# Deeper weight prefetch, deferred first-block weight splits, and a re-timed handover between the two layers

A Trainium2 kernel in Tile, reviewed for correctness before it was run.

## The reference

~~~python
import numpy as np
import jax
import jax.numpy as jnp
def _softmax(x, axis=-1):
    return jax.nn.softmax(x, axis=axis)
def _gelu(x):
    return jax.nn.gelu(x, approximate=True)
def _silu(x):
    return jax.nn.silu(x)
def _sigmoid(x):
    return jax.nn.sigmoid(x)
def _layernorm(x, axis=-1, eps=1e-5):
    m = jnp.mean(x, axis=axis, keepdims=True)
    v = jnp.var(x, axis=axis, keepdims=True)
    return (x - m) / jnp.sqrt(v + eps)
def _scatter_add(tgt, idx, src, axis=0):
    return tgt.at[idx].add(src)
def _segment_sum(src, seg, n):
    return jax.ops.segment_sum(src, seg, n)
kernel_name = 'mk_adj_resnorm_d2_adj_64_36567a'
def setup_inputs(seed: int = 0):
    np.random.seed(seed)
    _w = jnp.asarray
    def _rec_inputs():
        import jax
        import jax.numpy as jnp
        _gk = jax.random.key(seed)
        x = -0.0002928 + 1 * jax.random.normal(jax.random.fold_in(_gk, 1), (8, 2048, 64), jnp.float32)
        _w = (1.0 + jnp.arange(2048, dtype=jnp.float32)) ** -0.5
        _w = _w / _w.mean()
        _pij = jnp.clip(0.00390625 * _w[:, None] * _w[None, :], 0.0, 1.0)
        _a = jax.random.uniform(jax.random.fold_in(_gk, 2), (2048, 2048)) < _pij
        _a = jnp.logical_or(_a, jnp.swapaxes(_a, -1, -2))
        _a = jnp.logical_or(_a, jnp.eye(2048, dtype=bool))
        _af = _a.astype(jnp.float32)
        _af = _af / jnp.maximum(_af.sum(-1, keepdims=True), 1.0)
        adj = _af
        return x, adj
    x, adj = _rec_inputs()
    def _L0_gnn_setup():
        import jax, jax.numpy as jnp
        import numpy as np
        key = jax.random.key(seed)
        ks = jax.random.split(key, 5)
        B, N, IN, OUT, K, D = (32, 2048, 64, 64, 3, 16)
        x = jax.random.normal(ks[0], (B, N, IN), dtype=jnp.float32)
        A = jax.random.uniform(ks[1], (N, N), dtype=jnp.float32)
        A = A / jnp.sum(A, axis=-1, keepdims=True)
        embedding = jax.random.normal(ks[2], (N, D), dtype=jnp.float32) * 0.3
        weight = jax.random.normal(ks[3], (D, K, IN, OUT), dtype=jnp.float32) * 0.1
        bias = jax.random.normal(ks[4], (D, OUT), dtype=jnp.float32) * 0.1
        return {'x': x, 'A': A, 'embedding': embedding, 'weight': weight, 'bias': bias}
    _L0_gnn_all = _L0_gnn_setup()
    _L0_gnn_in = {k: v for k, v in _L0_gnn_all.items() if k in ('embedding', 'weight', 'bias', )}
    del _L0_gnn_all
    def _L1_gnn_setup():
        import jax, jax.numpy as jnp
        import numpy as np
        CHEB_K = 3
        EMBED_DIM = 16
        DIM_IN = 64
        DIM_OUT = 64
        key = jax.random.key(seed)
        k1, k2, k3, k4, k5 = jax.random.split(key, 5)
        B, N, C, D = (32, 2048, DIM_IN, EMBED_DIM)
        x = jax.random.normal(k1, (B, N, C), dtype=jnp.float32)
        node_embeddings = jax.random.normal(k2, (N, D), dtype=jnp.float32)
        lap = jax.random.normal(k3, (N, N), dtype=jnp.float32) / jnp.sqrt(jnp.float32(N))
        weights_pool = jax.random.normal(k4, (D, CHEB_K + 1, C, DIM_OUT), dtype=jnp.float32) * 0.05
        bias_pool = jax.random.normal(k5, (D, DIM_OUT), dtype=jnp.float32) * 0.05
        return {'x': x, 'node_embeddings': node_embeddings, 'lap': lap, 'weights_pool': weights_pool, 'bias_pool': bias_pool}
    _L1_gnn_all = _L1_gnn_setup()
    _L1_gnn_in = {k: v for k, v in _L1_gnn_all.items() if k in ('node_embeddings', 'weights_pool', 'bias_pool', )}
    del _L1_gnn_all
    return {
        "x": x,
        "adj": adj,
        "L0_gnn_embedding": _L0_gnn_in["embedding"],
        "L0_gnn_weight": _L0_gnn_in["weight"],
        "L0_gnn_bias": _L0_gnn_in["bias"],
        "L1_gnn_node_embeddings": _L1_gnn_in["node_embeddings"],
        "L1_gnn_weights_pool": _L1_gnn_in["weights_pool"],
        "L1_gnn_bias_pool": _L1_gnn_in["bias_pool"],
    }
def reference(x, adj, L0_gnn_embedding, L0_gnn_weight, L0_gnn_bias, L1_gnn_node_embeddings, L1_gnn_weights_pool, L1_gnn_bias_pool):
    import jax
    import jax.numpy as jnp
    def _L0_gnn_ref(x, A, embedding, weight, bias):
        import jax, jax.numpy as jnp
        import numpy as np
        K = weight.shape[1]
        N = A.shape[-2]
        w = jnp.einsum('nd,dkio->nkio', embedding, weight)
        b = jnp.einsum('nd,do->no', embedding, bias)
        As = [jnp.eye(N, dtype=x.dtype)]
        if K > 1:
            As.append(A)
        for _ in range(2, K):
            As.append(2.0 * (A @ As[-1]) - As[-2])
        A_stack = jnp.stack(As, 0)
        x_g = jnp.einsum('knm,bmc->bnkc', A_stack, x)
        out = jnp.einsum('bnki,nkio->bno', x_g, w)
        return out + b
    def _L1_gnn_ref(x, node_embeddings, lap, weights_pool, bias_pool):
        import jax, jax.numpy as jnp
        import numpy as np
        CHEB_K = 3
        EMBED_DIM = 16
        DIM_IN = 64
        DIM_OUT = 64
        N = node_embeddings.shape[0]
        support_set = [jnp.eye(N, dtype=x.dtype), lap]
        for _ in range(2, CHEB_K):
            support_set.append(2.0 * lap @ support_set[-1] - support_set[-2])
        apt = jax.nn.softmax(jax.nn.relu(node_embeddings @ node_embeddings.T), axis=1)
        support_set.append(apt)
        supports = jnp.stack(support_set, axis=0)
        weights = jnp.einsum('nd,dkio->nkio', node_embeddings, weights_pool)
        bias = node_embeddings @ bias_pool
        x_g = jnp.einsum('knm,bmc->bknc', supports, x)
        x_g = jnp.transpose(x_g, (0, 2, 1, 3))
        out = jnp.einsum('bnki,nkio->bno', x_g, weights) + bias
        return out
    x = _layernorm(x + _L0_gnn_ref(x, adj, L0_gnn_embedding, L0_gnn_weight, L0_gnn_bias), axis=-1)
    x = _layernorm(x + _L1_gnn_ref(x, L1_gnn_node_embeddings, adj, L1_gnn_weights_pool, L1_gnn_bias_pool), axis=-1)
    return x
~~~

## The kernel before

This version passed the check below.

~~~python
from contextlib import ExitStack
import concourse.bass as bass
import concourse.tile as tile
from concourse import mybir
from concourse.masks import make_identity
from concourse._compat import with_exitstack
F32 = mybir.dt.float32
F32R = mybir.dt.float32r
AF = mybir.ActivationFunctionType
ALU = mybir.AluOpType
AX = mybir.AxisListType
P = 128
N = 2048
B = 8
C = 64
D = 16
NJ = N // P
BC = B * C
NB = 256
NBLK = N // NB
SB = NB // P
BQ = BC // P
GROUPS = NB * B // P
LN_EPS = 1e-5
V0 = C // 2
V1 = C // 4
class Pinned:
    def __init__(self, tc, engine):
        self._tc, self._engine = tc, engine
    def __getattr__(self, name):
        f = getattr(self._engine, name)
        def call(*args, **kwargs):
            return self._tc.keep_in_program_order(f(*args, **kwargs))
        return call
@with_exitstack
def two_graph_layers(ctx: ExitStack, tc: tile.TileContext, x, x_t, adj_b, layers, out):
    nc = tc.nc
    PSUM = bass.MemoryType.PSUM
    pe, dve, act, pool = (Pinned(tc, e) for e in (nc.tensor, nc.vector, nc.scalar, nc.gpsimd))
    sp = Pinned(tc, nc.sync)
    const = ctx.enter_context(tc.tile_pool(name="const", bufs=1))
    feat = ctx.enter_context(tc.tile_pool(name="feat", bufs=1))
    stream = ctx.enter_context(tc.tile_pool(name="stream", bufs=4))
    wgt = ctx.enter_context(tc.tile_pool(name="wgt", bufs=1))
    two = ctx.enter_context(tc.tile_pool(name="two", bufs=2))
    one = ctx.enter_context(tc.tile_pool(name="one", bufs=1))
    four = ctx.enter_context(tc.tile_pool(name="four", bufs=4))
    small = ctx.enter_context(tc.tile_pool(name="small", bufs=2))
    dram = ctx.enter_context(tc.tile_pool(name="dram", bufs=1, space=bass.MemoryType.DRAM))
    ps_acc = ctx.enter_context(tc.tile_pool(name="ps_acc", bufs=2, space=PSUM))
    ps_big = ctx.enter_context(tc.tile_pool(name="ps_big", bufs=2, space=PSUM))
    def heads(t):
        return t.rearrange("p (b c) -> p b c", b=B)
    def big(name):
        return ps_big.tile([P, 2, 512], F32, tag="big", name=name)
    def copy(i, dst, src, scale=None):
        if i % 2:
            act.activation(dst, src, AF.Copy, scale=scale or 1.0)
        elif scale:
            dve.tensor_scalar(dst, src, scale, None, op0=ALU.mult)
        else:
            dve.tensor_copy(dst, src)
    X = [None] * NJ
    u_all = feat.tile([P, NJ, BC], F32, tag="u", name="u")
    U = [u_all[:, j, :] for j in range(NJ)]
    def new_x(j):
        X[j] = feat.tile([P, BC], F32, tag=f"x{j}", name=f"x{j}")
        return X[j]
    for j in range(NJ):
        act.dma_start(out=new_x(j), in_=x[j * P:(j + 1) * P, :])
    def halves(a, h, lo):
        dve.tensor_copy(h, a)
        dve.tensor_tensor(lo, a, h.bitcast(F32), op=ALU.subtract)
        return h.bitcast(F32), lo.bitcast(F32)
    raw = []
    for li, (emb_t, _, _, bias) in enumerate(layers):
        e = two.tile([P, NB], F32, tag="acc", name="eraw")
        pool.dma_start(out=e, in_=emb_t.rearrange("d (c n) -> (d c) n", c=NBLK))
        b = four.tile([D, C], F32, tag="f2k", name="braw")
        pool.dma_start(out=b, in_=bias)
        raw.append((e, b))
    ident = const.tile([P, P], F32, tag="ident", name="ident")
    make_identity(nc, ident)
    w_room = wgt.tile([P, NB * C], F32, tag="w", name="w")
    eps = const.tile([P, 1], F32, tag="eps", name="eps")
    nc.vector.memset(eps, LN_EPS)
    mask = const.tile([P, 4], F32, tag="mask", name="mask")
    e01 = [const.tile([P, 2, NB], F32R, tag=f"e01{i}", name=f"e01{i}") for i in range(2)]
    es = [const.tile([P, NB], F32R, tag=f"es{i}", name=f"es{i}") for i in range(2)]
    bst = [const.tile([P, C], F32R, tag=f"bst{i}", name=f"bst{i}") for i in range(2)]
    s1 = const.tile([P, N], F32R, tag="s1", name="s1")
    for t in (*e01, *bst, *es, s1):
        nc.gpsimd.memset(t.bitcast(F32), 0.0)
    cst = const.tile([P, NJ], F32, tag="cst", name="cst")
    inv = const.tile([P, NJ], F32, tag="inv", name="inv")
    estk = []
    for li, (e, b) in enumerate(raw):
        hl = one.tile([P, 2, NB], F32R, tag="sq", name="hl")
        eh = halves(e, hl[:, 0, :], hl[:, 1, :])
        hb = four.tile([D, 2, C], F32R, tag="f2k", name="hb")
        bh = halves(b, hb[:, 0, :], hb[:, 1, :])
        ed = dram.tile([4 * D, N], F32, tag=f"ed{li}", name=f"ed{li}")
        for q in range(4):
            pool.dma_start(out=ed[q * D:(q + 1) * D, :].rearrange("d (c n) -> (d c) n", c=NBLK), in_=eh[q % 2])
            pool.dma_start(out=bst[li][q * D:(q + 1) * D, :].bitcast(F32), in_=bh[q // 2])
        estk.append(ed)
    dve.tensor_reduce(mask, ident.rearrange("p (q n b) -> p n q b", q=4, n=4), AX.XY, ALU.add)
    wd = {k: [dram.tile([P, 8, P], F32, tag=f"wd{k}{c}", name=f"wd{k[0]}{k[1]}{c}") for c in range(v // 8)]
          for k, v in {(0, 0): V0, (0, 1): V1, (1, 0): V0, (1, 1): V0}.items()}
    raw_weights = {}
    def load_weights(li, kk, c, room=None):
        part = slice(8 * c, 8 * c + 8)
        a = room[0] if room else one.tile([P, 8, P], F32, tag="wraw", name="wraw")
        act.dma_start(out=a, in_=layers[li][1][kk][:, part, :])
        third = None
        if kk == 0:
            third = room[1] if room else one.tile([P, 8, C], F32, tag="wthird", name="wthird")
            act.dma_start(out=third, in_=layers[li][2][:, part, :])
        raw_weights[li, kk, c] = a, third
    def split_weights(li, kk, c, room=None):
        a, third = raw_weights.pop((li, kk, c))
        if kk == 0:
            dve.tensor_tensor(a[:, :, 0:C], a[:, :, 0:C], third, op=ALU.subtract)
        s = one.tile([P, 8, P], F32R, tag="wsplit", name="wsplit") if room is None else room
        dve.tensor_copy(s, a)
        for r in (32, 96):
            dve.tensor_tensor(s[r:r + 32, :, :], a[r:r + 32, :, :], s[r:r + 32, :, :].bitcast(F32),
                              op=ALU.subtract)
        pool.dma_start(out=wd[li, kk][c], in_=s.bitcast(F32))
        return s
    bxd = {(li, j): dram.tile([NB * B, C], F32, tag=f"bx{li}{j}", name=f"bx{li}{j}")
           for li in range(2) for j in range(NBLK)}
    pd = {(li, j): dram.tile([P, GROUPS * C], F32, tag=f"pd{li}{j}", name=f"pd{li}{j}")
          for li in range(2) for j in range(NBLK)}
    x1d = [dram.tile([NB * B, C], F32, tag=f"x1d{j}", name=f"x1d{j}") for j in range(NBLK)]
    cd = [dram.tile([2, SB, P], F32, tag=f"cd{j}", name=f"cd{j}") for j in range(NBLK)]
    def rows_of(t):
        return t.rearrange("(s p) o -> p s o", p=P)
    def load_s1():
        for q in range(4):
            pool.dma_start(out=s1[q * D:(q + 1) * D, :].bitcast(F32), in_=estk[1][(q // 2) * D:(q // 2 + 1) * D, :])
    class Ahead:
        def __init__(self, bufs, new, load, order):
            self.bufs, self.new, self.load = bufs, new, load
            self.order, self.ready = list(order), []
        def next(self):
            while len(self.ready) < self.bufs and self.order:
                t = self.new()
                self.load(t, self.order.pop(0))
                self.ready.append(t)
            return self.ready.pop(0)
    adj = Ahead(4, lambda: stream.tile([P, 4, NB], F32, tag="a", name="a"),
                lambda t, jm: sp.dma_start(out=t, in_=adj_b[jm[0]][:, jm[1]:jm[1] + 4, :]),
                [(j, m) for _ in range(4) for j in range(NBLK) for m in range(0, NJ, 4)])
    wst = Ahead(2, lambda: two.tile([P, 8, P], F32R, tag="wst", name="wst"),
                lambda t, c: sp.dma_start(out=t.bitcast(F32), in_=c),
                [wd[k][c] for k in ((0, 0), (0, 1), (1, 0), (1, 1)) for _ in range(NBLK)
                 for c in range((V1 if k == (0, 1) else V0) // 8)])
    class Stage:
        def __init__(self, n, li, kk, j):
            self.n, self.li, self.kk, self.j = n, li, kk, j
            self.half = (li, kk) == (0, 1)
            self.units = C // 2 if self.half else C
            self.e01 = e01[n % 2]
            self.t = None
        def load_e(self):
            cols = slice(self.j * NB, (self.j + 1) * NB)
            for h in range(2):
                pool.dma_start(out=self.e01[64 * h:64 * h + 64, h, :].bitcast(F32), in_=estk[self.li][:, cols])
            if self.half:
                pool.dma_start(out=es[self.j % 2][0:4 * D, :].bitcast(F32), in_=estk[1][:, cols])
            if (self.li, self.kk) == (1, 1):
                self.c = two.tile([P, 2, NB], F32, tag="c", name="c")
                pool.dma_start(out=self.c, in_=cd[self.j].rearrange("k s p -> k (s p)").partition_broadcast(P))
        def load_acc(self):
            self.acc = two.tile([P, GROUPS, C], F32, tag="acc", name="acc")
            if self.kk == 0:
                pool.dma_start(out=self.acc, in_=rows_of(bxd[self.li, self.j]))
            else:
                sp.dma_start(out=self.acc, in_=pd[self.li, self.j].rearrange("p (s o) -> p s o", o=C))
        def features(self):
            if self.t is None:
                self.t = two.tile([P, NB, B], F32, tag="t", name="t")
            return self.t
        def load_xt(self):
            t = self.features()
            pool.dma_start(out=t[0:C, :, :], in_=x_t[:, self.j * NB:(self.j + 1) * NB, :])
        def bias(self):
            ps = big("pb")
            for s in range(SB):
                pe.matmul(ps[:, s, 0:C], self.e01[:, 0, s * P:(s + 1) * P], bst[self.li], start=True, stop=True)
            for s in range(SB):
                j = SB * self.j + s
                bx = four.tile([P, BC], F32, tag="f2k", name="bx")
                dve.tensor_tensor(heads(bx), heads(X[j]), ps[:, s, None, 0:C].to_broadcast([P, B, C]), op=ALU.add)
                rows = bxd[self.li, self.j].rearrange("(n b) o -> n b o", b=B)[s * P:(s + 1) * P]
                pool.dma_start(out=rows, in_=heads(bx))
        def weights(self, g):
            if g % 4 == 0:
                self.ws = wst.next()
            if g == 0:
                self.w = w_room[:, 0:NB * self.units].rearrange("p (n o) -> p n o", n=NB)
            ps = big("pw")
            psv = ps.rearrange("p a (u n) -> p (a u) n", n=NB)
            for i in range(4):
                pe.matmul(psv[:, i, :], self.ws[:, 2 * (g % 4) + i // 2, :], self.e01[:, i % 2, :],
                          start=True, stop=True)
            copy(g, self.w[:, :, 4 * g:4 * g + 4], psv.rearrange("p u n -> p n u"))
        def apply(self, c):
            ps = big("po")
            s0 = 4 * c
            t = self.t.rearrange("p n b -> p (n b)")
            for s in range(4):
                for q in range(4):
                    n0 = (s0 + s) * 16 + 4 * q
                    rows, nodes = slice(n0 * B, n0 * B + 32), slice(n0, n0 + 4)
                    if self.half:
                        for h in range(2):
                            r = slice(64 * h, 64 * h + 64)
                            pe.matmul(ps[32 * q:32 * q + 32, h, s * P:(s + 1) * P], t[r, rows],
                                      self.w[r, nodes, :].rearrange("p n o -> p (n o)"), start=True, stop=True)
                    else:
                        psv = ps.rearrange("p a (s x) -> p (a s) x", s=2)
                        pe.matmul(psv[32 * q:32 * q + 32, s, :], t[:, rows],
                                  self.w[:, nodes, :].rearrange("p n o -> p (n o)"), start=True, stop=True)
            acc = self.acc[:, s0:s0 + 4, :]
            for i in range(4):
                if self.half:
                    for h in range(2):
                        dst = acc[:, :, 32 * h:32 * h + 32]
                        src = ps[:, h, :].rearrange("p (s n o) -> p s n o", s=4, n=4)[:, :, i, :]
                        dve.scalar_tensor_tensor(dst, src, mask[:, i:i + 1], dst, op0=ALU.mult, op1=ALU.add)
                else:
                    src = ps.rearrange("p a (s n o) -> p (a s) n o", s=2, n=4)[:, :, i, :]
                    dve.scalar_tensor_tensor(acc, src, mask[:, i:i + 1], acc, op0=ALU.mult, op1=ALU.add)
        def post(self, part, s0=0, s1=GROUPS):
            a = self.acc[:, s0:s1, :]
            flat = a.rearrange("p s o -> p (s o)")
            g = s1 - s0
            if self.kk == 0:
                if part == 0:
                    pool.dma_start(out=pd[self.li, self.j], in_=flat)
                return
            if part == 0:
                mean = small.tile([P, GROUPS], F32, tag="mean", name="mean")[:, 0:g]
                dve.tensor_reduce(mean, a, AX.X, ALU.add)
                dve.tensor_scalar(mean, mean, 1.0 / C, None, op0=ALU.mult)
                dve.tensor_tensor(a, a, mean[:, :, None].to_broadcast([P, g, C]), op=ALU.subtract)
                if s0 == 0:
                    self.sq = one.tile([P, GROUPS, C], F32, tag="sq", name="sq")
                act.activation(self.sq[:, s0:s1, :].rearrange("p s o -> p (s o)"), flat, AF.Square)
            elif part == 1:
                dev = small.tile([P, GROUPS], F32, tag="dev", name="dev")[:, 0:g]
                dve.tensor_reduce(dev, self.sq[:, s0:s1, :], AX.X, ALU.add)
                act.activation(dev, dev, AF.Sqrt, bias=eps, scale=1.0 / C)
                self.dev = dev
            else:
                rstd = small.tile([P, GROUPS], F32, tag="rstd", name="rstd")[:, 0:g]
                dve.reciprocal(rstd, self.dev)
                dve.tensor_tensor(a, a, rstd[:, :, None].to_broadcast([P, g, C]), op=ALU.mult)
                if self.li == 1:
                    rows = slice(self.j * NB * B + s0 * P, self.j * NB * B + s1 * P)
                    (pool if s1 - s0 == GROUPS else sp).dma_start(out=rows_of(out[rows, :]), in_=a)
                    return
                pool.dma_start(out=rows_of(x1d[self.j]), in_=a)
                nodes = x1d[self.j].rearrange("(n b) o -> n (b o)", b=B)
                for s in range(SB):
                    pool.dma_start(out=new_x(SB * self.j + s), in_=nodes[s * P:(s + 1) * P, :])
        def turn(self, k, slabs):
            ps = big("pt")
            psv = ps.rearrange("p a (q n) -> p (a q) n", n=P)
            for s in range(SB):
                for q in range(BQ):
                    pe.transpose(psv[:, s * BQ + q, :], slabs[SB * self.j + s][:, q * P:(q + 1) * P], ident)
            t = self.features()
            for s in range(SB):
                for par in range(2):
                    src = psv[64 * par:64 * par + 64, s * BQ:(s + 1) * BQ, :]
                    copy(s, t[64 * k:64 * k + 64, s * P:(s + 1) * P, par::2], src.rearrange("p q n -> p n q"))
        def graph(self):
            if self.kk == 0:
                return [(self.product_u(), self.end_u)]
            v = (self.turned(U, self.adjacency()), self.end_v)
            return [v] if self.li == 0 else [v, (self.turned(X, self.softmax()), self.end_z)]
        def adjacency(self):
            a = None
            for m in range(NJ):
                if m % 4 == 0:
                    a = adj.next()
                yield a[:, m % 4, :]
        def softmax(self):
            for m in range(NJ):
                yield self.p[m // 2][:, m % 2, :]
        def product_u(self):
            self.acc_u = ps_acc.tile([P, SB, BC], F32, tag="acc", name="pu")
            for m, a in enumerate(self.adjacency()):
                for s in range(SB):
                    pe.matmul(self.acc_u[:, s, :], a[:, s * P:(s + 1) * P], X[m],
                              start=(m == 0), stop=(m == NJ - 1))
                    yield 2
        def end_u(self):
            for s in range(SB):
                j = SB * self.j + s
                copy(s, U[j], self.acc_u[:, s, :])
        def turned(self, stationary, moving):
            self.acc_t = ps_acc.tile([P, BQ, NB], F32, tag="acc", name="pv")
            for m, a in enumerate(moving):
                for q in range(BQ):
                    pe.matmul(self.acc_t[:, q, :], stationary[m][:, q * P:(q + 1) * P], a,
                              start=(m == 0 and q % 2 == 0), stop=(m == NJ - 1 and q % 2 == 1))
                    yield 1
        def end_v(self):
            t = self.features()
            for h in range(2 if self.half else 1):
                for par in range(2):
                    src = self.acc_t[64 * par:64 * par + 64, :, :].rearrange("p q n -> p n q")
                    copy(1 - h, t[64 * h:64 * h + 64, :, par::2], src, 2.0)
        def end_z(self):
            t = self.features()
            for half in range(SB):
                n = slice(half * P, half * P + P)
                for par in range(2):
                    r = slice(64 * par, 64 * par + 64)
                    dve.tensor_tensor(t[64:128, n, par::2], self.acc_t[r, :, n].rearrange("p q n -> p n q"),
                                      self.c[r, 1, n, None].to_broadcast([64, P, BQ]), op=ALU.mult)
        def scores(self, c):
            ps = big("ps")
            for i in range(2):
                m = 2 * c + i
                pe.matmul(ps[:, 0, i * NB:(i + 1) * NB], s1[:, m * P:(m + 1) * P], self.e01[:, 0, :],
                          start=True, stop=True)
            p = four.tile([P, 2, NB], F32, tag="f2k", name="p")
            dve.scalar_tensor_tensor(p, ps[:, 0, :].rearrange("p (m n) -> p m n", m=2), 0.0,
                                     self.c[:, 0, None, :].to_broadcast([P, 2, NB]),
                                     op0=ALU.max, op1=ALU.subtract)
            act.activation(p.rearrange("p m n -> p (m n)"), p.rearrange("p m n -> p (m n)"), AF.Exp)
            self.p[c] = p
        def scores_of_rows(self, s, h):
            ps = big("pr")
            for i in range(2):
                at = (2 * h + i) * 512
                pe.matmul(ps[:, i, :], es[self.j % 2][:, s * P:(s + 1) * P], s1[:, at:at + 512],
                          start=True, stop=True)
            flat = ps.rearrange("p a x -> p (a x)")
            if h == 0:
                self.top = small.tile([P, 2], F32, tag="top", name="top")
            dve.tensor_reduce(self.top[:, h:h + 1], flat, AX.X, ALU.max)
            act.activation(w_room[:, (s + 4) * N + h * 1024:(s + 4) * N + (h + 1) * 1024], flat, AF.Relu)
        def statistics(self, s):
            j = SB * self.j + s
            r = w_room[:, (s + 4) * N:(s + 5) * N]
            dve.tensor_reduce(cst[:, j:j + 1], self.top, AX.X, ALU.max)
            dve.tensor_scalar(cst[:, j:j + 1], cst[:, j:j + 1], 0.0, None, op0=ALU.max)
            low = small.tile([P, 1], F32, tag="low", name="low")
            dve.tensor_scalar(low, cst[:, j:j + 1], -1.0, None, op0=ALU.mult)
            total = small.tile([P, 1], F32, tag="total", name="total")
            act.activation(r, r, AF.Exp, bias=low, accum_out=total)
            dve.reciprocal(inv[:, j:j + 1], total)
        def store_c(self):
            for k, a in enumerate((cst, inv)):
                pool.dma_start(out=cd[self.j][k].rearrange("s p -> p s"),
                               in_=a[:, SB * self.j:SB * self.j + SB])
    later = [(0, 1, c) for c in range(V1 // 8)] + [(1, k, c) for k in range(2) for c in range(V0 // 8)]
    stages = [Stage(n, n // 16, n // 8 % 2, n % 8) for n in range(32)]
    stages[0].load_e()
    def units(x):
        return x.rearrange("p j x -> p (j x)").rearrange("p (v x) -> p v x", v=8)
    for c in range(V0 // 8):
        load_weights(0, 0, c, (units(u_all[:, 4 + 3 * c:6 + 3 * c, :]), units(u_all[:, 6 + 3 * c:7 + 3 * c, :])))
    for c, new in enumerate((
            lambda: one.tile([P, 8, P], F32R, tag="wsplit", name="wsplit"),
            lambda: one.tile([P, 8, P], F32R, tag="wraw", name="wsplit"),
            lambda: units(u_all[:, 2:4, :]).bitcast(F32R),
            lambda: one.tile([P, 8, P], F32R, tag="sq", name="wsplit"))):
        made = split_weights(0, 0, c, new())
        if c < 2:
            wst.ready.append(made)
    wst.order = wst.order[2:]
    plans = [{} for _ in stages]
    def put(n, i, f, *args):
        plans[n].setdefault(i, []).append((f, args))
    def spread(n, first, last, jobs):
        for i, job in enumerate(jobs):
            put(n, first + (last - first) * i // max(len(jobs) - 1, 1), *job)
    for n, st in enumerate(stages):
        late = n < 24
        weights = [(st.weights, g) for g in range(st.units // 4)]
        if n == 15:
            spread(n, 44, 62, weights)
        elif st.half:
            spread(n + 1, 2, 16, weights)
        elif late:
            spread(n + 1, 1, 34, weights)
        else:
            spread(n, 52 if n == 24 else 28, 124, weights)
        if n + 1 < len(stages):
            if st.kk == 0:
                put(n + 1, 37, st.turn, 1, U)
            at, gap, posts = (8, 14, 30) if n == 15 else (20, 14, 44) if st.half else (42, 9, 56) if late else (10, 9, 24)
            for c in range(4):
                put(n + 1, at + gap * (c // 2), st.apply, c)
            for k in range(3):
                put(n + 1, posts + (3 if late else 4) * k, st.post, k)
            put(n, 54 if 8 < n < 16 else 44 if n < 25 else 30, stages[n + 1].load_e)
        if st.kk == 0:
            put(*((n, 28) if n else (1, 0)), st.bias)
            if st.li == 0:
                put(max(n, 1), 20 if n else 4, st.load_xt)
            else:
                put(n, 47, st.turn, 0, X)
        put(*((n, 48) if n else (1, 26)), st.load_acc)
        if st.half:
            for s, h, place in ((0, 0, 26), (0, 1, 29), (1, 0, 40), (1, 1, 43)):
                put(n + 1, place - (14 if n == 15 else 0), st.scores_of_rows, s, h)
            for s, place in enumerate((31, 45)):
                put(n + 1, place - (14 if n == 15 else 0), st.statistics, s)
            put(n + 1, 62, st.store_c)
        if (st.li, st.kk) == (1, 1):
            st.p = [None] * 8
            for c in range(8):
                put(n, 40 + 8 * c, st.scores, c)
        if 1 <= n <= len(later):
            put(n + 1, 10, load_weights, *later[n - 1])
            put(n + 1, 52, split_weights, *later[n - 1])
    put(4, 8, load_s1)
    for n, st in enumerate(stages):
        done = 0
        todo = sorted(plans[n])
        def catch_up():
            while todo and todo[0] <= done:
                for f, args in plans[n][todo.pop(0)]:
                    f(*args)
        for product, end in st.graph():
            for k in product:
                done += k
                catch_up()
            if stages[n].half and n < 15:
                put(n + 1, 6, end)
            else:
                end()
        done = 1000
        catch_up()
    last = stages[-1]
    for i in range(4 + 3):
        if i < 4:
            last.apply(i)
        for k in (2, 1, 0):
            if 0 <= i - 1 - k < 4:
                last.post(k, 4 * (i - 1 - k), 4 * (i - k))
def kernel(x, adj, L0_gnn_embedding, L0_gnn_weight, L0_gnn_bias,
           L1_gnn_node_embeddings, L1_gnn_weights_pool, L1_gnn_bias_pool):
    import numpy as np
    import concourse.bacc as bacc
    from concourse.bass_utils import run_bass_kernel_spmd
    def laid(a, shape, order, flat):
        return np.ascontiguousarray(np.asarray(a).reshape(shape).transpose(order)).reshape(flat)
    def four_times(a):
        return np.ascontiguousarray(np.repeat(a[:, None], 4, axis=1)).reshape(P, *a.shape[2:])
    arrays = {
        "x": laid(x, (B, N, C), (1, 0, 2), (N, BC)),
        "x_t": laid(x, (B, N, C), (2, 1, 0), (C, N, B)),
        "adj_b": laid(adj, (NBLK, NB, NJ, P), (0, 3, 2, 1), (NBLK, P, NJ, NB)),
    }
    for li, (emb, weight, bias) in enumerate((
            (L0_gnn_embedding, L0_gnn_weight, L0_gnn_bias),
            (L1_gnn_node_embeddings, L1_gnn_weights_pool, L1_gnn_bias_pool))):
        weight = np.asarray(weight)
        arrays[f"embt{li}"] = laid(emb, (N, D), (1, 0), (D, N))
        arrays[f"bias{li}"] = laid(bias, (D, C), (0, 1), (D, C))
        arrays[f"w{li}0"] = four_times(laid(weight[:, 0:2], (D, 2, C, V0, 2), (4, 0, 3, 1, 2), (2, D, V0, P)))
        arrays[f"w{li}2"] = four_times(laid(weight[:, 2], (D, C, V0, 2), (3, 0, 2, 1), (2, D, V0, C)))
        if li:
            arrays["w11"] = four_times(laid(weight[:, 2:4], (D, 2, C, V0, 2), (4, 0, 3, 1, 2), (2, D, V0, P)))
        else:
            arrays["w01"] = four_times(laid(weight[:, 2], (D, C, 2, V1, 2), (4, 0, 3, 2, 1), (2, D, V1, P)))
    nc = bacc.Bacc("TRN2", target_bir_lowering=False, num_devices=1, dynamic_dma_scratch_size=4096)
    ap = {name: nc.dram_tensor(f"in_{name}", a.shape, mybir.dt.from_np(a.dtype), kind="ExternalInput").ap()
          for name, a in arrays.items()}
    out = nc.dram_tensor("out", (N * B, C), F32, kind="ExternalOutput").ap()
    layers = [(ap[f"embt{li}"], (ap[f"w{li}0"], ap[f"w{li}1"]), ap[f"w{li}2"], ap[f"bias{li}"])
              for li in range(2)]
    with tile.TileContext(nc) as tc:
        two_graph_layers(tc, ap["x"], ap["x_t"], ap["adj_b"], layers, out)
    r = run_bass_kernel_spmd(nc, [{f"in_{name}": a for name, a in arrays.items()}], core_ids=[0])
    return laid(r.results[0]["out"], (N, B, C), (1, 0, 2), (B, N, C))
~~~

## The change

The change gives the streamed weight tiles a third slot and pays for part of it by moving the `wthird` scratch onto the `f2k` slots. Two of the four start-up weight splits move into stage 1, so that the first matmuls start sooner. At the boundary between the layers, the last block of layer 0 is normalised and reloaded in two halves, so that `X[14]` and `X[15]` arrive earlier. The row-score work in that stage and `load_s1` move later to make room.

~~~diff
--- before.py
+++ after.py
@@ -43,8 +43,9 @@
     stream = ctx.enter_context(tc.tile_pool(name="stream", bufs=4))
     wgt = ctx.enter_context(tc.tile_pool(name="wgt", bufs=1))
     two = ctx.enter_context(tc.tile_pool(name="two", bufs=2))
     one = ctx.enter_context(tc.tile_pool(name="one", bufs=1))
+    three = ctx.enter_context(tc.tile_pool(name="three", bufs=3))
     four = ctx.enter_context(tc.tile_pool(name="four", bufs=4))
     small = ctx.enter_context(tc.tile_pool(name="small", bufs=2))
     dram = ctx.enter_context(tc.tile_pool(name="dram", bufs=1, space=bass.MemoryType.DRAM))
     ps_acc = ctx.enter_context(tc.tile_pool(name="ps_acc", bufs=2, space=PSUM))
@@ -113,9 +114,9 @@
         a = room[0] if room else one.tile([P, 8, P], F32, tag="wraw", name="wraw")
         act.dma_start(out=a, in_=layers[li][1][kk][:, part, :])
         third = None
         if kk == 0:
-            third = room[1] if room else one.tile([P, 8, C], F32, tag="wthird", name="wthird")
+            third = room[1] if room else four.tile([P, 8, C], F32, tag="f2k", name="wthird")
             act.dma_start(out=third, in_=layers[li][2][:, part, :])
         raw_weights[li, kk, c] = a, third
     def split_weights(li, kk, c, room=None):
         a, third = raw_weights.pop((li, kk, c))
@@ -151,9 +152,9 @@
             return self.ready.pop(0)
     adj = Ahead(4, lambda: stream.tile([P, 4, NB], F32, tag="a", name="a"),
                 lambda t, jm: sp.dma_start(out=t, in_=adj_b[jm[0]][:, jm[1]:jm[1] + 4, :]),
                 [(j, m) for _ in range(4) for j in range(NBLK) for m in range(0, NJ, 4)])
-    wst = Ahead(2, lambda: two.tile([P, 8, P], F32R, tag="wst", name="wst"),
+    wst = Ahead(3, lambda: three.tile([P, 8, P], F32R, tag="wst", name="wst"),
                 lambda t, c: sp.dma_start(out=t.bitcast(F32), in_=c),
                 [wd[k][c] for k in ((0, 0), (0, 1), (1, 0), (1, 1)) for _ in range(NBLK)
                  for c in range((V1 if k == (0, 1) else V0) // 8)])
     class Stage:
@@ -176,9 +177,9 @@
             self.acc = two.tile([P, GROUPS, C], F32, tag="acc", name="acc")
             if self.kk == 0:
                 pool.dma_start(out=self.acc, in_=rows_of(bxd[self.li, self.j]))
             else:
-                sp.dma_start(out=self.acc, in_=pd[self.li, self.j].rearrange("p (s o) -> p s o", o=C))
+                pool.dma_start(out=self.acc, in_=pd[self.li, self.j].rearrange("p (s o) -> p s o", o=C))
         def features(self):
             if self.t is None:
                 self.t = two.tile([P, NB, B], F32, tag="t", name="t")
             return self.t
@@ -261,12 +262,13 @@
                 if self.li == 1:
                     rows = slice(self.j * NB * B + s0 * P, self.j * NB * B + s1 * P)
                     (pool if s1 - s0 == GROUPS else sp).dma_start(out=rows_of(out[rows, :]), in_=a)
                     return
-                pool.dma_start(out=rows_of(x1d[self.j]), in_=a)
+                queue = pool if g == GROUPS else sp
+                queue.dma_start(out=rows_of(x1d[self.j][s0 * P:s1 * P, :]), in_=a)
                 nodes = x1d[self.j].rearrange("(n b) o -> n (b o)", b=B)
-                for s in range(SB):
-                    pool.dma_start(out=new_x(SB * self.j + s), in_=nodes[s * P:(s + 1) * P, :])
+                for s in range(s0 * SB // GROUPS, s1 * SB // GROUPS):
+                    queue.dma_start(out=new_x(SB * self.j + s), in_=nodes[s * P:(s + 1) * P, :])
         def turn(self, k, slabs):
             ps = big("pt")
             psv = ps.rearrange("p a (q n) -> p (a q) n", n=P)
             for s in range(SB):
@@ -366,16 +368,14 @@
     def units(x):
         return x.rearrange("p j x -> p (j x)").rearrange("p (v x) -> p v x", v=8)
     for c in range(V0 // 8):
         load_weights(0, 0, c, (units(u_all[:, 4 + 3 * c:6 + 3 * c, :]), units(u_all[:, 6 + 3 * c:7 + 3 * c, :])))
-    for c, new in enumerate((
-            lambda: one.tile([P, 8, P], F32R, tag="wsplit", name="wsplit"),
-            lambda: one.tile([P, 8, P], F32R, tag="wraw", name="wsplit"),
-            lambda: units(u_all[:, 2:4, :]).bitcast(F32R),
-            lambda: one.tile([P, 8, P], F32R, tag="sq", name="wsplit"))):
-        made = split_weights(0, 0, c, new())
-        if c < 2:
-            wst.ready.append(made)
+    split_rooms = [one.tile([P, 8, P], F32R, tag="wsplit", name="wsplit"),
+                   one.tile([P, 8, P], F32R, tag="wraw", name="wsplit"),
+                   units(u_all[:, 2:4, :]).bitcast(F32R),
+                   one.tile([P, 8, P], F32R, tag="sq", name="wsplit")]
+    for c in range(2):
+        wst.ready.append(split_weights(0, 0, c, split_rooms[c]))
     wst.order = wst.order[2:]
     plans = [{} for _ in stages]
     def put(n, i, f, *args):
         plans[n].setdefault(i, []).append((f, args))
@@ -395,13 +395,17 @@
             spread(n, 52 if n == 24 else 28, 124, weights)
         if n + 1 < len(stages):
             if st.kk == 0:
                 put(n + 1, 37, st.turn, 1, U)
-            at, gap, posts = (8, 14, 30) if n == 15 else (20, 14, 44) if st.half else (42, 9, 56) if late else (10, 9, 24)
+            at, gap, posts = (8, 11, None) if n == 15 else (20, 14, 44) if st.half else (42, 9, 56) if late else (10, 9, 24)
             for c in range(4):
                 put(n + 1, at + gap * (c // 2), st.apply, c)
-            for k in range(3):
-                put(n + 1, posts + (3 if late else 4) * k, st.post, k)
+            if n == 15:
+                for k in range(6):
+                    put(n + 1, (17 if k < 3 else 29) + k, st.post, k % 3, k // 3 * 8, k // 3 * 8 + 8)
+            else:
+                for k in range(3):
+                    put(n + 1, posts + (3 if late else 4) * k, st.post, k)
             put(n, 54 if 8 < n < 16 else 44 if n < 25 else 30, stages[n + 1].load_e)
         if st.kk == 0:
             put(*((n, 28) if n else (1, 0)), st.bias)
             if st.li == 0:
@@ -410,20 +414,22 @@
                 put(n, 47, st.turn, 0, X)
         put(*((n, 48) if n else (1, 26)), st.load_acc)
         if st.half:
             for s, h, place in ((0, 0, 26), (0, 1, 29), (1, 0, 40), (1, 1, 43)):
-                put(n + 1, place - (14 if n == 15 else 0), st.scores_of_rows, s, h)
+                put(n + 1, place + (12 if n == 15 else 0), st.scores_of_rows, s, h)
             for s, place in enumerate((31, 45)):
-                put(n + 1, place - (14 if n == 15 else 0), st.statistics, s)
+                put(n + 1, place + (12 if n == 15 else 0), st.statistics, s)
             put(n + 1, 62, st.store_c)
         if (st.li, st.kk) == (1, 1):
             st.p = [None] * 8
             for c in range(8):
                 put(n, 40 + 8 * c, st.scores, c)
         if 1 <= n <= len(later):
             put(n + 1, 10, load_weights, *later[n - 1])
             put(n + 1, 52, split_weights, *later[n - 1])
-    put(4, 8, load_s1)
+    put(1, 3, split_weights, 0, 0, 2, split_rooms[2])
+    put(1, 9, split_weights, 0, 0, 3, split_rooms[3])
+    put(4, 48, load_s1)
     for n, st in enumerate(stages):
         done = 0
         todo = sorted(plans[n])
         def catch_up():
~~~

## The check

The check is the build for the chip, then a run in the instruction-level simulator with its race detector on. The run must end, and the outputs must be finite and agree with the reference within bounds. The ways it can end:

A. it passes
B. a data race: two accesses to the same memory (SBUF, PSUM or DRAM) that nothing orders, a PSUM bank conflict among them
C. a semaphore race: a wait that different increments can meet, or an increment or clear that is not ordered with a wait and can change what the wait sees
D. deadlock or hang: instructions wait on each other for ever, whether the build finds the cycle, the simulator stops, or the run times out
E. NaN or inf turns up in an output or on the way
F. wrong values: finite, but they differ from the reference by more than the check allows
G. a read of memory that was never written or still holds another tile's data, or an access out of bounds
H. the build refuses the kernel: no space, an operand or instruction that the hardware rules do not allow, or a check of the builder such as low-precision accumulation
I. the chip stops the program with an error

## The review, before the run

**Weight stream, first trips: least trusted.** Only chunks 0 and 1 are split up front: `wst.ready.append(split_weights(0, 0, c, split_rooms[c]))`. `wst.order = wst.order[2:]` then leaves `wd[0,0][2]` at the head of the order. The writers of chunks 2 and 3 are now `put(1, 3, split_weights, 0, 0, 2, ...)` and `put(1, 9, split_weights, 0, 0, 3, ...)`.

The reader is `wst.next()`, called in `weights(g)` when `g % 4 == 0`. Stage 0's sixteen jobs go out through `spread(n + 1, 1, 34, weights)`, at position `1 + 33*i//15` of plan 1. That puts g=0 at 1, g=1 at 3, g=4 at 9 and g=8 at 18.

- **Position 1, g=0.** `ready` holds 2 tiles and `bufs` is now 3, so `while len(self.ready) < self.bufs` runs once. It issues `sp.dma_start(out=t.bitcast(F32), in_=c)` with `c = wd[0,0][2]`. The write of that DRAM tile is issued at position 3. In `product_u`, `done` goes 2, 4, ..., so position 1 runs on the first trip and position 3 on the second.
- **Position 9, g=4.** `ready` holds 2 again, so `wd[0,0][3]` is loaded. The split of chunk 3 has the same key. It was put after the stage loop, so it comes behind the weights job in that list. This load also precedes its write.

Tile derives dependencies from the order in which accesses are traced. The load therefore gets no read-after-write edge, and the later store only waits for the load. Pinned order does not help, because the read really comes first in the code. Groups g=8 to 15 of block 0 would use the stale tiles.

With the old depth of 2, the first `next()` loaded nothing, and all four splits preceded every load. The third buffer and the deferred splits together break this. The load reads DRAM that nothing has written. If the simulator did not refuse it, NaN would enter the PE.

**SBUF space.** Bytes per partition:

| Pool | Bytes |
|---|---|
| const | about 15552 |
| feat | 65536 |
| stream | 16384 |
| wgt | 65536 |
| two | 28672 |
| one | 12288 |
| three | 12288 |
| four | 8192 |
| small | about 576 |

The sum is about 225024. The limit is about 225100, a little under 224 KiB less the 4 KiB scratch. It fits with about 100 bytes to spare.

**`f2k` slots.** `wthird` is [P, 8, C], which is 2 KiB and equals the slot. It lives from position 10 to 52 in stages 4 to 7, beside two `bx` tiles. Three of four slots are in use, so there is no cycle.

**`wst` slots.** In steady state there are two ready tiles and one finished tile. The new load waits only for PE work issued earlier, so there is no cycle.

**Split rooms.** `u_all[:, 2:4, :]` is first overwritten by stage 1's `end_u`, after the split and its store. The raw weights of chunks 2 and 3 sit in `u_all` slabs 10 to 15, still untouched in stage 1. Tag `sq` is free until stage 9, and the `wraw` room is next claimed at (2, 10).

**Half posts.** `apply` 0 and 1 run at 8 and cover groups 0 to 7; the first posts run at 17 to 19. `apply` 2 and 3 run at 19; the second posts run at 32 to 34. Each 8-group half is 1024 rows, or 128 nodes, so the `x1d` slices and `range(s0 * SB // GROUPS, s1 * SB // GROUPS)` agree. `X[14]` and `X[15]` are replaced before m=14 (done 56) and m=15 (done 60).

**Scores for n=15.** They run at 38 to 57, with `store_c` at 62. They use `w_room` columns 8192 to 12287, above the half-width weights, and stage 16's weights start only in plan 17. `es[1]` is not reloaded in between.

**`load_s1` and `load_acc`.** `s1` is first read in stage 9, so (4, 48) is early enough. The `pd` read moves to the pool queue and Tile still tracks it.

**PSUM.** Tile shapes and start flags are unchanged.

Chances: A 4%, B 3%, C 1%, D 6%, E 12%, F 3%, G 64%, H 6%, I 1%.

Forecast: G.

## The result

The version produced NaN or inf.

~~~text
NonfiniteError: wd002_189 has 131072 nan elements, 100%
~~~

## The repair

A later version passed the same check. Against the failing version:

~~~diff
--- before.py
+++ after.py
@@ -108,7 +108,7 @@
     dve.tensor_reduce(mask, ident.rearrange("p (q n b) -> p n q b", q=4, n=4), AX.XY, ALU.add)
     wd = {k: [dram.tile([P, 8, P], F32, tag=f"wd{k}{c}", name=f"wd{k[0]}{k[1]}{c}") for c in range(v // 8)]
           for k, v in {(0, 0): V0, (0, 1): V1, (1, 0): V0, (1, 1): V0}.items()}
-    raw_weights = {}
+    raw_weights, written = {}, set()
     def load_weights(li, kk, c, room=None):
         part = slice(8 * c, 8 * c + 8)
         a = room[0] if room else one.tile([P, 8, P], F32, tag="wraw", name="wraw")
@@ -128,6 +128,7 @@
             dve.tensor_tensor(s[r:r + 32, :, :], a[r:r + 32, :, :], s[r:r + 32, :, :].bitcast(F32),
                               op=ALU.subtract)
         pool.dma_start(out=wd[li, kk][c], in_=s.bitcast(F32))
+        written.add(((li, kk), c))
         return s
     bxd = {(li, j): dram.tile([NB * B, C], F32, tag=f"bx{li}{j}", name=f"bx{li}{j}")
            for li in range(2) for j in range(NBLK)}
@@ -141,11 +142,12 @@
         for q in range(4):
             pool.dma_start(out=s1[q * D:(q + 1) * D, :].bitcast(F32), in_=estk[1][(q // 2) * D:(q // 2 + 1) * D, :])
     class Ahead:
-        def __init__(self, bufs, new, load, order):
-            self.bufs, self.new, self.load = bufs, new, load
+        def __init__(self, bufs, new, load, order, written=None):
+            self.bufs, self.new, self.load, self.written = bufs, new, load, written
             self.order, self.ready = list(order), []
         def next(self):
-            while len(self.ready) < self.bufs and self.order:
+            while (len(self.ready) < self.bufs and self.order
+                   and (self.written is None or self.order[0] in self.written)):
                 t = self.new()
                 self.load(t, self.order.pop(0))
                 self.ready.append(t)
@@ -154,9 +156,9 @@
                 lambda t, jm: sp.dma_start(out=t, in_=adj_b[jm[0]][:, jm[1]:jm[1] + 4, :]),
                 [(j, m) for _ in range(4) for j in range(NBLK) for m in range(0, NJ, 4)])
     wst = Ahead(3, lambda: three.tile([P, 8, P], F32R, tag="wst", name="wst"),
-                lambda t, c: sp.dma_start(out=t.bitcast(F32), in_=c),
-                [wd[k][c] for k in ((0, 0), (0, 1), (1, 0), (1, 1)) for _ in range(NBLK)
-                 for c in range((V1 if k == (0, 1) else V0) // 8)])
+                lambda t, kc: sp.dma_start(out=t.bitcast(F32), in_=wd[kc[0]][kc[1]]),
+                [(k, c) for k in ((0, 0), (0, 1), (1, 0), (1, 1)) for _ in range(NBLK)
+                 for c in range((V1 if k == (0, 1) else V0) // 8)], written)
     class Stage:
         def __init__(self, n, li, kk, j):
             self.n, self.li, self.kk, self.j = n, li, kk, j
~~~

## Which parts matter

Each of these was run through the same check:

- only the part of the repair at lines 111 to 111 (from `raw_weights = {}`) of the failing version: produced NaN or inf, as before
- only the part of the repair at lines 144 to 148 (from `def __init__(self, bufs, new, load, order):`) of the failing version: produced NaN or inf, as before
- the repair without its part at lines 131 to 131 (from `return s`) of the failing version: was refused by the build ("IndexError: pop from empty list /   line 443, in two_graph_layers: catch_up() /   line 439, in catch_up: f(*args)")
- the repair without its part at lines 157 to 159 (from `lambda t, c: sp.dma_start(out=t.bitcast(F32), in_=c),`) of the failing version: produced NaN or inf, as before

## Why

**The fault.** Three changes act together. `for c in range(2): wst.ready.append(split_weights(0, 0, c, split_rooms[c]))` writes only chunks 0 and 1 before the stages begin. `put(1, 3, split_weights, 0, 0, 2, split_rooms[2])` and `put(1, 9, split_weights, 0, 0, 3, split_rooms[3])` move the other two into plan 1. `wst = Ahead(3, ...)` makes the prefetch one tile deeper.

**The order of events.** Stage 0's weight jobs sit in plan 1 at `1 + 33*i//15`, so g=0 is at 1, g=4 at 9 and g=8 at 18. `product_u` yields 2 per matmul.

- At `done` = 2, positions 0 and 1 run. `weights(0)` calls `wst.next()`. `ready` holds 2 tiles, 2 < 3, and the head of the order is `wd[0, 0][2]`. The loop issues `sp.dma_start(out=t.bitcast(F32), in_=c)` on it.
- At `done` = 4, position 3 runs. Only now does `split_weights` issue `pool.dma_start(out=wd[li, kk][c], in_=s.bitcast(F32))` for chunk 2.

Tile derives its edges from the order in which accesses are traced. The load therefore has no earlier write to wait for, and the store can only be placed after the load.

**The message.** The name `f"wd{k[0]}{k[1]}{c}"` gives `wd002` for layer 0, kk 0, chunk 2. Its shape `[P, 8, P]` is 128 × 8 × 128 = 131072 elements. "131072 nan elements, 100%" is thus the whole tile, never written. The simulator fills such memory with NaN.

**A second early load.** At position 9, `weights(4)` was put during the stage loop and the split of chunk 3 after it. So `wd[0, 0][3]` would also be loaded before its write. The message names `wd002` alone, so this one is read from the code.

**Why the earlier version passed.** All four splits were issued before any stage. With a depth of 2, the first `next()` loaded nothing either. With a depth of 2 and the deferred splits, chunk 2 would be loaded at 9 (written at 3) and chunk 3 at 18 (written at 9), so going back to `Ahead(2, ...)` should also be enough (not run).

**The repair.** It is one mechanism in four parts. `written` records each stored chunk, and `written.add(((li, kk), c))` fills it after the store. `next()` stops loading when `self.order[0]` is not in the set. The `wst` order becomes keys, and the set is passed in.

Traced again: g=0 loads nothing and leaves one tile ready. At 9 chunk 2 is loaded and the loop stops at chunk 3. At 18 chunk 3 and the next tile are loaded. Every load is now traced after its store, so Tile orders it. This cures the fault and does not merely hide it.

The runs of parts agree:
- The line 111 part alone and the `next()` part alone leave the NaN, because `wst` is still ungated.
- Without lines 157 to 159 `written` stays None for `wst`, and the NaN returns.
- Without `written.add` no load is ever allowed. The two ready tiles go to g=0 and g=4, and the third call, at g=8, gives "pop from empty list".

Removing line 111 alone, or the `next()` part alone, was not run.

**Not involved.** The split posts, the moved row scores, `load_s1`, the `f2k` home of `wthird`, the `pd` queue and the third slot's space all remain in the passing version.

**Not settled.** The suffix `_189` is not explained by anything shown. The message does not name an instruction. That it is the load's read, and not a store of bad data, follows from the repair, which only holds back loads.

## On a chip

Yes, by the code: the load would fetch whatever bytes the DRAM tile held, and nothing would make it wait for the split's store. Block 0 of layer 0 would then form output channels 32 to 63 from those bytes in place of the split weights, with no error to be expected. What unwritten DRAM holds on a chip is not shown.

## The review in hindsight

The review named the cause and the tile: "It issues `sp.dma_start(out=t.bitcast(F32), in_=c)` with `c = wd[0,0][2]`. The write of that DRAM tile is issued at position 3." Counting `ready` against the new depth, and placing the weights jobs against the two `put` calls, decided it. It also found the second early load at position 9.

It chose another letter: G at 64%, with E at 12%. The step that slipped is "If the simulator did not refuse it, NaN would enter the PE." That put a refusal ahead of NaN, although the sentence before it had rightly said that the load reads DRAM that nothing has written, a read that G's wording also covers. Here the simulator did not refuse the read but reported the NaN. Every `wd` tile has its own tag, `f"wd{k}{c}"`, in a pool with `bufs=1`, and is made once, so there is no earlier tile of its tag. It is plain never-written DRAM, which the simulator fills with NaN, and read here as F32 it gave E. The NaN was also reported on `wd002` itself and not first at the PE.

The space count and the slot and score checks agree with the repaired version, which keeps those lines and passes.

## What to carry to other kernels

When a prefetch is made deeper, or the producer of a prefetched buffer is moved later, count again which item each call loads and at which point in the code that item is written. Tile derives a read's waits from the writes that were traced before it, so a load traced too early gets no wait for its write, even if it goes through DRAM. Where producer and prefetch are scheduled separately, let the code that issues the prefetch check that the store of its next item has already been traced, and check that the consumer never meets an empty queue.
